# Reordering of the gate, product and high/low split steps on ScalarE and VectorE in the feed-forward stage, with the layer-norm activations spread over several steps

A Trainium2 kernel in raw Bass, reviewed for correctness before it was run.

## The reference

~~~python
import numpy as np
import jax
import jax.numpy as jnp
def _softmax(x, axis=-1):
    return jax.nn.softmax(x, axis=axis)
def _gelu(x):
    return jax.nn.gelu(x, approximate=True)
def _silu(x):
    return jax.nn.silu(x)
def _sigmoid(x):
    return jax.nn.sigmoid(x)
def _layernorm(x, axis=-1, eps=1e-05):
    m = jnp.mean(x, axis=axis, keepdims=True)
    v = jnp.var(x, axis=axis, keepdims=True)
    return (x - m) / jnp.sqrt(v + eps)
def _scatter_add(tgt, idx, src, axis=0):
    return tgt.at[idx].add(src)
def _segment_sum(src, seg, n):
    return jax.ops.segment_sum(src, seg, n)
kernel_name = 'mk_hybrid_d1_jaxref_r8_db9910'
def setup_inputs(seed: int=0):
    np.random.seed(seed)
    _w = jnp.asarray
    def _L0_attn_a_setup():
        import jax, jax.numpy as jnp
        import numpy as np
        D_MODEL = 256
        NUM_HEADS = 16
        DK = D_MODEL // NUM_HEADS
        key = jax.random.key(seed)
        kx, kq, kk, kv, ko = jax.random.split(key, 5)
        s = 1.0 / np.sqrt(D_MODEL)
        return {'x': jax.random.normal(kx, (4, 256, D_MODEL), dtype=jnp.float32), 'Wq': jax.random.normal(kq, (D_MODEL, D_MODEL), dtype=jnp.float32) * s, 'Wk': jax.random.normal(kk, (D_MODEL, D_MODEL), dtype=jnp.float32) * s, 'Wv': jax.random.normal(kv, (D_MODEL, D_MODEL), dtype=jnp.float32) * s, 'Wo': jax.random.normal(ko, (D_MODEL, D_MODEL), dtype=jnp.float32) * s}
    _L0_attn_a_in = _L0_attn_a_setup()
    def _L0_attn_b_setup():
        import jax, jax.numpy as jnp
        import numpy as np
        B, L, H, NH = (2, 256, 256, 16)
        K = H // NH
        EPS = 1e-05
        SCALE = K ** (-0.5)
        def _gla(q, k, v, g):
            def step(S, xs):
                q_t, k_t, v_t, g_t = xs
                S = jnp.exp(g_t)[:, :, None] * S + k_t[:, :, None] * v_t[:, None, :]
                o_t = jnp.einsum('bk,bkv->bv', q_t, S)
                return (S, o_t)
            S0 = jnp.zeros((q.shape[0], q.shape[2], v.shape[2]), dtype=q.dtype)
            xs = (jnp.swapaxes(q, 0, 1), jnp.swapaxes(k, 0, 1), jnp.swapaxes(v, 0, 1), jnp.swapaxes(g, 0, 1))
            _, o = jax.lax.scan(step, S0, xs)
            return jnp.swapaxes(o, 0, 1)
        key = jax.random.key(seed)
        k0, k1, k2, k3, k4 = jax.random.split(key, 5)
        std = 0.02
        return {'hidden_states': jax.random.normal(k0, (B, L, H), dtype=jnp.float32), 'Wq': jax.random.normal(k1, (K, H), dtype=jnp.float32) * std, 'Wk': jax.random.normal(k2, (K, H), dtype=jnp.float32) * std, 'Wog': jax.random.normal(k3, (H, H), dtype=jnp.float32) * std, 'Wig': jax.random.normal(k4, (H, H), dtype=jnp.float32) * std, 'g_weight': jnp.ones((H,), dtype=jnp.float32)}
    _L0_attn_b_in = _L0_attn_b_setup()
    def _L0_ffn_setup():
        import jax, jax.numpy as jnp
        import numpy as np
        HIDDEN = 256
        INTER = 1024
        COMPRESSION = 128.9
        def _n_ctrl(out_size, in_size):
            return max(16, int(out_size * in_size / COMPRESSION))
        def _catmull_rom_grid(n_ctrl, n_samples):
            t = np.linspace(0.0, n_ctrl - 1.0, n_samples, dtype=np.float64)
            i = np.clip(np.floor(t).astype(np.int64), 0, n_ctrl - 2)
            f = (t - i).astype(np.float32)
            idx = np.stack([np.clip(i + k, 0, n_ctrl - 1) for k in (-1, 0, 1, 2)], axis=0)
            return (jnp.asarray(idx.astype(np.int32)), jnp.asarray(f))
        def spline_reconstruct(control_points, out_size, in_size):
            n = out_size * in_size
            idx, f = _catmull_rom_grid(control_points.shape[0], n)
            p0, p1, p2, p3 = (control_points[idx[0]], control_points[idx[1]], control_points[idx[2]], control_points[idx[3]])
            f2 = f * f
            f3 = f2 * f
            w = 0.5 * (2.0 * p1 + (p2 - p0) * f + (2.0 * p0 - 5.0 * p1 + 4.0 * p2 - p3) * f2 + (3.0 * p1 - p0 - 3.0 * p2 + p3) * f3)
            return w.reshape(out_size, in_size)
        key = jax.random.key(seed)
        k0, k1, k2, k3 = jax.random.split(key, 4)
        hidden_states = jax.random.normal(k0, (4, 256, HIDDEN), dtype=jnp.float32)
        gate_cp = jax.random.normal(k1, (_n_ctrl(INTER, HIDDEN),), dtype=jnp.float32) * 0.02
        up_cp = jax.random.normal(k2, (_n_ctrl(INTER, HIDDEN),), dtype=jnp.float32) * 0.02
        down_cp = jax.random.normal(k3, (_n_ctrl(HIDDEN, INTER),), dtype=jnp.float32) * 0.02
        return {'hidden_states': hidden_states, 'gate_cp': gate_cp, 'up_cp': up_cp, 'down_cp': down_cp}
    _L0_ffn_in = _L0_ffn_setup()
    _d = {'L0_attn_a_x': _L0_attn_a_in['x'], 'L0_attn_a_Wq': _L0_attn_a_in['Wq'], 'L0_attn_a_Wk': _L0_attn_a_in['Wk'], 'L0_attn_a_Wv': _L0_attn_a_in['Wv'], 'L0_attn_a_Wo': _L0_attn_a_in['Wo'], 'L0_attn_b_Wq': _L0_attn_b_in['Wq'], 'L0_attn_b_Wk': _L0_attn_b_in['Wk'], 'L0_attn_b_Wog': _L0_attn_b_in['Wog'], 'L0_attn_b_Wig': _L0_attn_b_in['Wig'], 'L0_attn_b_g_weight': _L0_attn_b_in['g_weight'], 'L0_ffn_gate_cp': _L0_ffn_in['gate_cp'], 'L0_ffn_up_cp': _L0_ffn_in['up_cp'], 'L0_ffn_down_cp': _L0_ffn_in['down_cp']}
    _x0 = _d['L0_attn_a_x']
    _d['L0_attn_a_x'] = jax.random.normal(jax.random.fold_in(jax.random.key(seed), 1), (16, 256, 256), dtype=_x0.dtype)
    del _x0
    return _d
def reference(L0_attn_a_x, L0_attn_a_Wq, L0_attn_a_Wk, L0_attn_a_Wv, L0_attn_a_Wo, L0_attn_b_Wq, L0_attn_b_Wk, L0_attn_b_Wog, L0_attn_b_Wig, L0_attn_b_g_weight, L0_ffn_gate_cp, L0_ffn_up_cp, L0_ffn_down_cp):
    def _L0_attn_a_ref(x, Wq, Wk, Wv, Wo):
        import jax, jax.numpy as jnp
        import numpy as np
        D_MODEL = 256
        NUM_HEADS = 16
        DK = D_MODEL // NUM_HEADS
        B, S, D = x.shape
        H, dk = (NUM_HEADS, DK)
        q = (x @ Wq.T).reshape(B, S, H, dk).transpose(0, 2, 1, 3)
        k = (x @ Wk.T).reshape(B, S, H, dk).transpose(0, 2, 1, 3)
        v = (x @ Wv.T).reshape(B, S, H, dk).transpose(0, 2, 1, 3)
        scores = jnp.einsum('bhqd,bhkd->bhqk', q, k) / jnp.sqrt(jnp.float32(dk))
        causal = jnp.tril(jnp.ones((S, S), dtype=bool))
        scores = jnp.where(causal, scores, jnp.finfo(scores.dtype).min)
        probs = jax.nn.softmax(scores, axis=-1)
        attn = jnp.einsum('bhqk,bhkd->bhqd', probs, v)
        attn = attn.transpose(0, 2, 1, 3).reshape(B, S, D)
        return attn @ Wo.T
    def _L0_attn_b_ref(hidden_states, Wq, Wk, Wog, Wig, g_weight):
        import jax, jax.numpy as jnp
        import numpy as np
        B, L, H, NH = (2, 256, 256, 16)
        K = H // NH
        EPS = 1e-05
        SCALE = K ** (-0.5)
        def _gla(q, k, v, g):
            def step(S, xs):
                q_t, k_t, v_t, g_t = xs
                S = jnp.exp(g_t)[:, :, None] * S + k_t[:, :, None] * v_t[:, None, :]
                o_t = jnp.einsum('bk,bkv->bv', q_t, S)
                return (S, o_t)
            S0 = jnp.zeros((q.shape[0], q.shape[2], v.shape[2]), dtype=q.dtype)
            xs = (jnp.swapaxes(q, 0, 1), jnp.swapaxes(k, 0, 1), jnp.swapaxes(v, 0, 1), jnp.swapaxes(g, 0, 1))
            _, o = jax.lax.scan(step, S0, xs)
            return jnp.swapaxes(o, 0, 1)
        x = hidden_states
        q = x @ Wq.T
        k_sig = jax.nn.sigmoid(x @ Wk.T)
        q = jax.nn.silu(q) * SCALE
        gf = jax.nn.log_sigmoid(-k_sig)
        o = _gla(q, k_sig, x, gf)
        go = o @ Wog.T + x @ Wig.T
        rms = o * jax.lax.rsqrt(jnp.mean(o * o, axis=-1, keepdims=True) + EPS) * g_weight
        return rms * go * jax.nn.sigmoid(go)
    def _L0_ffn_ref(hidden_states, gate_cp, up_cp, down_cp):
        import jax, jax.numpy as jnp
        import numpy as np
        HIDDEN = 256
        INTER = 1024
        COMPRESSION = 128.9
        def _n_ctrl(out_size, in_size):
            return max(16, int(out_size * in_size / COMPRESSION))
        def _catmull_rom_grid(n_ctrl, n_samples):
            t = np.linspace(0.0, n_ctrl - 1.0, n_samples, dtype=np.float64)
            i = np.clip(np.floor(t).astype(np.int64), 0, n_ctrl - 2)
            f = (t - i).astype(np.float32)
            idx = np.stack([np.clip(i + k, 0, n_ctrl - 1) for k in (-1, 0, 1, 2)], axis=0)
            return (jnp.asarray(idx.astype(np.int32)), jnp.asarray(f))
        def spline_reconstruct(control_points, out_size, in_size):
            n = out_size * in_size
            idx, f = _catmull_rom_grid(control_points.shape[0], n)
            p0, p1, p2, p3 = (control_points[idx[0]], control_points[idx[1]], control_points[idx[2]], control_points[idx[3]])
            f2 = f * f
            f3 = f2 * f
            w = 0.5 * (2.0 * p1 + (p2 - p0) * f + (2.0 * p0 - 5.0 * p1 + 4.0 * p2 - p3) * f2 + (3.0 * p1 - p0 - 3.0 * p2 + p3) * f3)
            return w.reshape(out_size, in_size)
        gate_w = spline_reconstruct(gate_cp, INTER, HIDDEN)
        up_w = spline_reconstruct(up_cp, INTER, HIDDEN)
        down_w = spline_reconstruct(down_cp, HIDDEN, INTER)
        gate = jnp.einsum('bsh,ih->bsi', hidden_states, gate_w)
        up = jnp.einsum('bsh,ih->bsi', hidden_states, up_w)
        inter = jax.nn.silu(gate) * up
        return jnp.einsum('bsi,hi->bsh', inter, down_w)
    x = L0_attn_a_x
    x = x + _L0_attn_a_ref(_layernorm(x, axis=-1), L0_attn_a_Wq, L0_attn_a_Wk, L0_attn_a_Wv, L0_attn_a_Wo)
    x = x + _L0_ffn_ref(_layernorm(x, axis=-1), L0_ffn_gate_cp, L0_ffn_up_cp, L0_ffn_down_cp)
    x = x + _L0_attn_b_ref(_layernorm(x, axis=-1), L0_attn_b_Wq, L0_attn_b_Wk, L0_attn_b_Wog, L0_attn_b_Wig, L0_attn_b_g_weight)
    x = x + _L0_ffn_ref(_layernorm(x, axis=-1), L0_ffn_gate_cp, L0_ffn_up_cp, L0_ffn_down_cp)
    return x
_drawn_inputs = setup_inputs
def setup_inputs(seed=0):
    import zlib
    import numpy as np
    out = dict(_drawn_inputs(seed))
    spreads = {'L0_attn_b_g_weight': (1.0, 0.2)}
    factors = {'L0_attn_b_Wog': 2.934}
    for name, (base, spread) in spreads.items():
        noise = np.random.default_rng([zlib.crc32(name.encode()), seed]).standard_normal(out[name].shape)
        drawn = base * np.exp(spread * noise) if base else spread * noise
        out[name] = jnp.asarray(drawn.astype(out[name].dtype))
    for name, factor in factors.items():
        out[name] = (out[name] * factor).astype(out[name].dtype)
    return out
~~~

## The kernel before

This version passed the check below.

Parts that the change does not touch are left out, as marked.

~~~python
from contextlib import ExitStack
import numpy as np
import concourse.bass as bass
from concourse import mybir
ACT = mybir.ActivationFunctionType
ALU = mybir.AluOpType
AX = mybir.AxisListType
F32 = mybir.dt.float32
F32R = mybir.dt.float32r
BF16 = mybir.dt.bfloat16
P = 128
B = 16
S = 256
D = 256
NT = B * S // P
TB = S // P
CT = D // P
H = 16
DK = D // H
HH = 8
NP = H // 2
EPS = 1e-5
NEG = -3.0e38
INTER = 1024
MT = INTER // P
N_CTRL = 2033
WIN = 6
FRONT = 2
BACK = 3
N_CP = FRONT + N_CTRL + BACK
NF = 42
NFX = 3 * NF
NB = 14
FSTEP = P + 1
FROWS = 3 * FSTEP
KG = 16
GROUPS = (0, 16, 32, 64, 96)
CROSS = 48
NEAR = (64, 96)
GR = 112
AM = 3 * P
GROW = 2.0 ** 60
BIG = 3.0e38
LEAD = 2
LAG = 4
BEHIND = 3
WDN = D + 4
HALF = 64
K_S = 3 * DK
K_ST = K_S + 2
PR = HH // 2
# ... lines 52 to 113 left out
def build(nc, x, a_wq, a_wk, a_wv, a_wo, b_wq, b_wk, b_wog, b_wig, g_weight, cpw_in, psi_in, feat_in, mom_in,
          starts, out):
    outer = ExitStack()
    with outer:
        def sb(name, shape, dt, where=outer):
            return where.enter_context(nc.sbuf_tensor(name, shape, dt))
        sems = {}
        def sem(name):
            sems[name] = outer.enter_context(nc.semaphore(name))
            return sems[name]
        bank = [outer.enter_context(nc.psum_tensor(f"bank{n}", [P, 512], F32)) for n in range(4)]
        pair_a = outer.enter_context(nc.psum_tensor("pair_a", [P, 2, 512], F32))
        pair_b = outer.enter_context(nc.psum_tensor("pair_b", [P, 2, 512], F32))
# ... lines 127 to 129 left out
        X = sb("X", [P, NT, D], F32)
# ... lines 131 to 154 left out
        fve = sb("fve", [P, 2 * TB], F32)
        frs = sb("frs", [P, 2 * TB], F32)
        fnegm = sb("fnegm", [P, 2 * TB], F32)
        fnmr = sb("fnmr", [P, 2 * TB], F32)
        spline = sb("spline", [P, 3 * MT, D], F32)
        wnat = spline[:, 0:6 * CT, :].rearrange("p (w o) c -> p w o c", w=6)
# ... lines 161 to 167 left out
        with ExitStack() as at:
            stack = sb("stack", [P, 2, 2, PR, 2, S], F32R, at)
            wq, wk = ((sb(n + "_hi", [P, CT, D], F32R, at), sb(n + "_lo", [P, CT, D], F32R, at))
                      for n in ("wq", "wk"))
            xn = sb("xn", [P, TB, D], F32, at)
            cpw = sb("cpw", [P, 3, MT, WIN], F32, at)
            cx = sb("cx", [P, 2, MT, 3, NF], F32R, at)
# ... lines 175 to 180 left out
            V = sb("V", [P, 2, TB, H, 32], F32, at)
# ... lines 182 to 190 left out
        with ExitStack() as ft:
            stk = sb("stk", [P, 2, MT, 2 * S], F32R, ft)
            xr = sb("xr", [P, 2 * TB, D], F32, ft)
            fs = sb("fs", [P, 2, 3, 2 * S], F32R, ft)
            gact = sb("gact", [P, 2, 2 * S], F32, ft)
# ... lines 196 to 220 left out
        wdx = nc.dram_tensor("wdx", [INTER + 1, D], F32, kind="Internal").ap()
        fx = nc.dram_tensor("fx", [2, 3 * FROWS + P, 2 * S], F32, kind="Internal").ap()
# ... lines 223 to 262 left out
        N_STACK = 6
        a_stk = [counted(f"a_stk{h}", 16 * N_STACK) for h in range(2)]
        a_md = [counted(f"a_md{h}", 64) for h in range(2)]
        passed_dve, passed_pool = sem("passed_dve"), sem("passed_pool")
        passed_act, passed_sp = sem("passed_act"), sem("passed_sp")
        s_out = sem("out_stored")
        def ffn_semaphores():
# ... lines 270 to 273 left out
            f.xl, f.ml = own("xl", CT), own("ml", 1)
            f.up, f.il, f.res = own("up", MT), own("il", MT), own("res", 2)
            f.dve = [f.bn, f.mv, f.nm, f.ve, f.xl, f.ml, f.up, f.il, f.res]
            f.rs, f.mr = own("rs", 1), own("mr", 1)
            f.pool = [f.rs, f.mr]
            f.xn, f.xh, f.mh = own("xn", 4), own("xh", CT), own("mh", 1)
            f.si, f.ih = own("si", MT), own("ih", MT)
            f.act = [f.xn, f.xh, f.mh, f.si, f.ih]
            f.xT, f.mp = own("xT", CT), own("mp", 1)
            f.gp, f.upp, f.dp = own("gp", MT), own("upp", MT), own("dp", MT + 1)
            f.pe = [f.xT, f.mp, f.gp, f.upp, f.dp]
            f.xw, f.mw, f.ld = own("xw", 64), own("mw", 32), own("ld", 16 * MT)
            f.sp = [f.xw, f.mw, f.ld]
            return f
        f_ = ffn_semaphores()
        def gla_semaphores():
# ... lines 290 to 295 left out
            f.dve = [f.bn, f.mv, f.nm, f.ve, f.xl, f.sf, f.rc, f.sb, f.qd, f.kd, f.am, f.vs]
            f.rs, f.mr = own("rs"), own("mr")
            f.rr, f.mu, f.res = own("rr"), own("mu", 2), own("res")
            f.pool = [f.rs, f.mr, f.rr, f.mu, f.res]
            f.xn, f.xh, f.gh, f.qs, f.kt, f.ks = own("xn", 2), own("xh"), own("gh"), own("qs"), own("kt"), own("ks")
            f.dt, f.de = own("dt"), own("de")
            f.wh, f.sq, f.rm, f.gs = own("wh"), own("sq", 2), own("rm", 2), own("gs")
            f.act = [f.xn, f.xh, f.gh, f.qs, f.kt, f.ks, f.dt, f.de, f.wh, f.sq, f.rm, f.gs]
            f.xT, f.qk, f.xw, f.ap, f.gi, f.o = own("xT"), own("qk"), own("xw"), own("ap"), own("gi"), own("o", 2)
            f.pe = [f.xT, f.qk, f.xw, f.ap, f.gi, f.o]
            return f
        g_ = gla_semaphores()
        def lead(eng, owned):
            for s in owned:
                eng.sem_inc(s, LEAD * per[s.name])
        def upto(s, b, k):
            return per[s.name] * (b + LEAD) + k
# ... lines 313 to 329 left out
        PAIRS = B // 2
        READY = (4, 7, 10)
# ... lines 332 to 356 left out
        def _(sp):
# ... lines 358 to 368 left out
            def stack_half(b, u, h, after_use=True):
                sp.wait_ge(a_qkh, upto(a_qkh, b, h + 1))
                sp.sem_inc(passed_sp, 1)
                sp.wait_ge(a_qkl, upto(a_qkl, b, h + 1))
                sp.sem_inc(passed_sp, 1)
                if after_use:
                    sp.wait_ge(a_stp, upto(a_stp, b - 2, 4 * h + 4))
# ... lines 376 to 408 left out
            def period(b, j, u, prev=True, nxt=True, nxt2=True, nxt3=True):
                if not isinstance(b, int) or b < B - 4:
                    ahead = bass.ds(TB * (b + 4), TB)
                    sp.dma_start(X[:, ahead, :], x_t[:, ahead, :]).then_inc(s_x[3], 16)
                max_rows(b, u, 1)
# ... lines 414 to 465 left out
            def store(g):
                sp.wait_ge(f_.res, upto(f_.res, g + PAIRS, 2))
                sp.dma_start(out_t[:, bass.ds(2 * TB * g, 2 * TB), :],
                             X[:, bass.ds(2 * TB * g, 2 * TB), :]).then_inc(s_out, 16)
            def load_gla_constants():
                sp.wait_ge(a_res, upto(a_res, B - 1, 1))
# ... lines 472 to 498 left out
        def _(pool):
# ... lines 500 to 521 left out
            def mask(b, p):
                pool.wait_ge(a_e, upto(a_e, b, p + 1))
                pool.sem_inc(passed_pool, 1)
                diag = prob[:, p % 4, :, 0:2 * P].rearrange("p h (t q) -> p h t q", t=2)
                pool.affine_select(out=diag, in_=diag, compare_op=ALU.is_ge, fill=0.0, base=0,
# ... lines 527 to 566 left out
            def ffn(base):
                def rstd4(g):
                    pool.wait_ge(f_.ve, upto(f_.ve, base + g, 1))
                    pool.wait_ge(f_.xn, upto(f_.xn, base + g - 1, 4))
                    pool.tensor_tensor(frs[:, :], fve[:, :], half_neg[:, :], ALU.pow).then_inc(f_.rs, 1)
                    pool.wait_ge(f_.rs, upto(f_.rs, base + g, 1))
                    pool.tensor_tensor(fnmr[:, :], fnegm[:, :], frs[:, :], ALU.mult).then_inc(f_.mr, 1)
                def period(g, u, prev=True, nxt=True, nxt2=True, nxt3=True):
                    if nxt3:
                        rstd4(g + 3)
                return rstd4, run_pairs(period)
            def g_rstd(n, u):
                pool.wait_ge(g_.ve, upto(g_.ve, n, 1))
                pool.tensor_tensor(rs[:, u, :], ve[:, u, :], half_neg[:, 0:TB], ALU.pow).then_inc(g_.rs, 1)
                pool.wait_ge(g_.rs, upto(g_.rs, n, 1))
                pool.tensor_tensor(nmr[:, u, :], negm[:, u, :], rs[:, u, :], ALU.mult).then_inc(g_.mr, 1)
            def g_rr(n):
                pool.wait_ge(g_.vs, upto(g_.vs, n, 1))
# ... lines 585 to 590 left out
            def g_residual(n):
# ... lines 592 to 594 left out
                pool.wait_ge(g_.mu, upto(g_.mu, n, 2))
                pool.sem_inc(passed_pool, 1)
                tok = X[:, bass.ds(TB * n, TB), :]
                pool.tensor_tensor(tok, tok, rms, ALU.add).then_inc(g_.res, 1)
            def gla():
# ... lines 600 to 633 left out
        def _(pe):
# ... lines 635 to 649 left out
            def turn_x(b, u):
                pe.wait_ge(a_xn, upto(a_xn, b, 2))
                for c in range(CT):
                    for t in range(TB):
                        i = pe.transpose(bank_t[:, S * c + P * t:S * c + P * t + P], xn[:, t, P * c:P * c + P], ident[:, :])
                i.then_inc(a_xT, 1)
            def proj_qk(b, u, h):
# ... lines 657 to 886 left out
            def ffn(base, tail, first):
                def turn_in(g, c, dst):
                    pe.wait_ge(f_.xn, upto(f_.xn, base + g, 4))
                    for t in range(2 * TB):
                        i = pe.transpose(dst[:, P * t:P * t + P], xr[:, t, P * c:P * c + P],
                                         ident[:, :])
                    i.then_inc(f_.xT, 1)
                def moments(g, dst):
                    pe.wait_ge(s_moml, 1)
# ... lines 896 to 900 left out
                def down(g, m):
                    pe.wait_ge(f_.il, upto(f_.il, base + g, m + 1))
                    for t in range(2 * TB):
                        if m == 0 and t % TB == 0:
# ... lines 905 to 912 left out
                def period(g, u, prev=True, nxt=True, nxt2=True, nxt3=True):
                    for m in range(MT):
# ... lines 915 to 922 left out
                        if not prev:
                            first(m)
                        if m == BEHIND and nxt2:
                            moments(g + 2, bank_t)
                        if m == MT - 1 and nxt3:
                            pe.wait_ge(f_.ml, upto(f_.ml, base + g + 2, 1))
                            turn_in(g + 3, 0, bank_t)
                            turn_in(g + 3, 1, bank_p)
                        if m >= BEHIND or prev:
                            down(g if m >= BEHIND else g - 1, (m - BEHIND) % MT)
                        if not nxt:
                            tail(m)
                def run():
                    run_pairs(period)(pe)
                    for m in range(MT - BEHIND, MT):
                        down(PAIRS - 1, m)
                return turn_in, moments, run
            def g_turn(n, u, dst=bank_t):
                pe.wait_ge(g_.xn, upto(g_.xn, n, 2))
                pe.wait_ge(g_.xl, upto(g_.xl, n - 1, 1))
                for c in range(CT):
                    for t in range(TB):
                        i = pe.transpose(dst[:, S * c + P * t:S * c + P * t + P], gx[u][:, t, P * c:P * c + P],
                                         ident[:, :])
                i.then_inc(g_.xT, 1)
            def g_project(n, u):
                pe.wait_ge(g_.xl, upto(g_.xl, n, 1))
# ... lines 950 to 1036 left out
            def last_output_used(m):
                if m == BEHIND:
                    pe.wait_ge(g_.rm, upto(g_.rm, B - 1, 2))
                    pe.wait_ge(g_.gs, upto(g_.gs, B - 1, 1))
            def last_attention(m):
# ... lines 1042 to 1046 left out
                if m == 2:
                    pe.wait_ge(a_res, upto(a_res, B - 2, 1))
                    proj_out(B - 1)
                if m == BEHIND:
                    pe.wait_ge(s_wdl, 4)
                if m == MT - 1:
# ... lines 1053 to 1065 left out
        def _(act):
# ... lines 1067 to 1095 left out
            def exps(b, p):
                act.wait_ge(a_stp, upto(a_stp, b, p + 1))
                act.wait_ge(a_pv, upto(a_pv, b, p - 3))
                act.activation(prob[:, p % 4], pair_a[:, :, P:4 * P], ACT.Exp,
                               scale=DK ** -0.5).then_inc(a_e, 1)
            def copy_o(b, h):
                act.wait_ge(a_pv, upto(a_pv, b, 4 * h + 4))
# ... lines 1103 to 1135 left out
            def high_down(n):
                act.wait_ge(s_wd, 256)
                rows = slice(2 * n, 2 * n + 2)
                act.activation(wd_hi[:, rows, :], wd_lo[:, rows, :].bitcast(F32), ACT.Copy).then_inc(s_wdh, 1)
            act.wait_ge(s_const, 5)
            for b in range(2):
                copy_xT(b, b, False)
                copy_qk(b, 0, b > 0)
                copy_qk(b, 1, b > 0)
                if b == 0:
                    copy_v(0, 0)
                if b == 1:
                    high_factors(0)
                    high_factors(1)
            def period(b, j, u, prev=True, nxt=True, nxt2=True, nxt3=True):
                for p in range(NP):
                    exps(b, p)
                    if isinstance(b, int) and b == 0:
                        if p < 4:
                            store_factors(p)
                        if p > 5:
                            store_down(p - 6)
                    if isinstance(b, int) and b == 1 and p < 2:
                        spread_rows(2 * p)
                        spread_rows(2 * p + 1)
                    if isinstance(b, int) and b == 1 and p == 4:
                        act.wait_ge(s_mom, 16)
                        act.activation(mom_hi[:, :, :], mom[:, :, :], ACT.Copy).then_inc(s_momh, 1)
                    if p == 7 and nxt2 and not nxt3:
                        f1_normalise(0)
                    if nxt and not nxt2:
                        if p in (2, 3):
                            f1_high_x(0, p - 2, (bank_t, bank_p)[p - 2])
                        if p == 5:
                            f1_high_moments(0, bank_p)
                        if p == 6:
                            f1_normalise(1)
                    if not nxt:
                        if p in (1, 7):
                            for c in range(CT):
                                f1_high_x(1 + p // 4, c, pair_b[:, c, :])
                        if p == 3:
                            f1_high_moments(1, pair_b[:, 0, :])
                        if p == 4:
                            f1_normalise(2)
                        if p in (2, 4, 6, 7):
                            high_down((p - 1) // 2)
                    if p == 0:
                        if prev:
                            copy_o(b - 1, 1)
                    if p == 2 and nxt2:
                        copy_xT(b + 2, u)
                    if p == 3:
                        if nxt2:
                            copy_qk(b + 2, 0)
                        if prev:
                            copy_att(b - 1)
                    if p == 4:
                        copy_o(b, 0)
                        if nxt:
                            copy_v(b + 1, 1 - u)
                    if p == 5 and nxt2:
                        copy_qk(b + 2, 1)
            attention = period
            def ffn(base, tail, first):
                def normalise4(g):
                    act.wait_ge(f_.mr, upto(f_.mr, base + g, 1))
                    act.wait_ge(f_.xT, upto(f_.xT, base + g - 1, CT))
                    act.sem_inc(passed_act, 1)
                    for t in range(2 * TB):
                        act.activation(xr[:, t, :], X[:, bass.ds(2 * TB * g + t, 1), :], ACT.Identity,
                                       bias=fnmr[:, t:t + 1], scale=frs[:, t:t + 1]).then_inc(f_.xn, 1)
                def high_x(g, c, src):
                    act.wait_ge(f_.xT, upto(f_.xT, base + g, c + 1))
                    act.wait_ge(f_.xw, upto(f_.xw, base + g - 1, 64))
                    act.activation(fs[:, 0, c, :], src[:, :], ACT.Copy).then_inc(f_.xh, 1)
                def high_moments(g, src):
                    act.wait_ge(f_.mp, upto(f_.mp, base + g, 1))
                    act.wait_ge(f_.mw, upto(f_.mw, base + g - 1, 32))
                    act.activation(fs[:, 0, CT, :], src[:, :], ACT.Copy).then_inc(f_.mh, 1)
                def silu(g, m):
                    act.wait_ge(f_.gp, upto(f_.gp, base + g, m + 1))
                    act.wait_ge(f_.up, upto(f_.up, base + g, m - 1))
                    act.activation(gact[:, m % 2, :], pair_a[:, m % 2, :], ACT.Silu).then_inc(f_.si, 1)
                def high_inner(g, m):
                    act.wait_ge(f_.up, upto(f_.up, base + g, m + 1))
                    if m < LAG:
                        act.wait_ge(f_.dp, upto(f_.dp, base + g - 1, m + 1 + MT - LAG + (m == LAG - 1)))
                    else:
                        act.wait_ge(f_.dp, upto(f_.dp, base + g, m + 1 - LAG))
                    act.activation(in_hi[:, m % LAG, :], inter[:, m % 2, :], ACT.Copy).then_inc(f_.ih, 1)
                def period(g, u, prev=True, nxt=True, nxt2=True, nxt3=True):
                    for m in range(MT):
                        if not prev:
                            first(m)
                        if m or prev:
                            high_inner(g if m else g - 1, (m - 1) % MT)
                        silu(g, m)
                        if m == BEHIND and nxt2:
                            high_moments(g + 2, bank_t)
                        if m == 5 and nxt3:
                            normalise4(g + 3)
                        if m == MT - 1 and nxt3:
                            high_x(g + 3, 0, bank_t)
                            high_x(g + 3, 1, bank_p)
                        if not nxt:
                            tail(m)
                def run():
                    run_pairs(period)(act)
                    high_inner(PAIRS - 1, MT - 1)
                return normalise4, high_x, high_moments, run
            def g_high_turned(n, u, src=bank_t):
                act.wait_ge(g_.xT, upto(g_.xT, n, 1))
                act.wait_ge(g_.gi, upto(g_.gi, n - 2, 1))
                act.activation(gT_hi[:, u], src[:, :].rearrange("p (c t) -> p c t", c=CT),
                               ACT.Copy).then_inc(g_.xh, 1)
            def g_high_x(n, u):
                act.wait_ge(g_.xn, upto(g_.xn, n, 2))
                act.wait_ge(g_.o, upto(g_.o, n - 2, 2))
                act.activation(val[:, u, :, 0:D], gx[u], ACT.Copy).then_inc(g_.gh, 1)
            def g_norm(n, u):
                act.wait_ge(g_.mr, upto(g_.mr, n, 1))
                act.wait_ge(g_.xT, upto(g_.xT, n - 2, 1))
                act.wait_ge(g_.gh, upto(g_.gh, n - 2, 1))
                act.sem_inc(passed_act, 1)
                for t in range(TB):
                    act.activation(gx[u][:, t, :], X[:, bass.ds(TB * n + t, 1), :], ACT.Identity,
                                   bias=nmr[:, u, t:t + 1], scale=rs[:, u, t:t + 1]).then_inc(g_.xn, 1)
            def g_activate(n, u):
                g_project_used(n, u)
                g_decay_tanh(n, u)
                g_decays(n, u)
            def g_project_used(n, u):
                act.wait_ge(g_.qk, upto(g_.qk, n, 1))
                act.wait_ge(g_.kd, upto(g_.kd, n - 2, 1))
                act.activation(kt, bank_p[0:GR, S:2 * S], ACT.Tanh, scale=0.5).then_inc(g_.kt, 1)
                act.activation(qs[:, u], bank_p[0:GR, 0:S], ACT.Silu).then_inc(g_.qs, 1)
            def g_decay_tanh(n, u):
                act.wait_ge(g_.kt, upto(g_.kt, n, 1))
                act.activation(dt, kt, ACT.Tanh, bias=quarter[0:GR, :], scale=0.25).then_inc(g_.dt, 1)
                act.activation(ks[:, u], kt, ACT.Copy, bias=0.5 * KG ** -0.5, scale=0.5 * KG ** -0.5).then_inc(g_.ks, 1)
            def g_decays(n, u):
                act.wait_ge(g_.dt, upto(g_.dt, n, 1))
                for rows, cut in (((0, 32), P), ((32, CROSS), 0), ((NEAR[0], GR), 64)):
                    to, of = dec[rows[0]:rows[1], u], dt[rows[0]:rows[1]]
                    if cut:
                        to, of = (v.rearrange("p (w s) -> p w s", s=cut)[:, :, 1:] for v in (to, of))
                    i = act.activation(to, of, ACT.Copy, bias=0.5, scale=-0.5)
                i.then_inc(g_.de, 1)
            def g_high_values(n, u):
                act.wait_ge(g_.xw, upto(g_.xw, n, 1))
                act.wait_ge(g_.o, upto(g_.o, n - 2, 2))
                act.activation(val[:, u, :, D:2 * D], pair_a[:, 1, :].rearrange("p (t c) -> p t c", t=TB),
                               ACT.Copy).then_inc(g_.wh, 1)
            def g_squares(n, u):
                act.wait_ge(g_.vs, upto(g_.vs, n - 1, 1))
                for q in range(TB):
                    act.wait_ge(g_.o, upto(g_.o, n, q + 1))
                    if q:
                        act.wait_ge(g_.sq, upto(g_.sq, n, 1))
                    else:
                        act.wait_ge(g_.sq, upto(g_.sq, n - 1, 2))
                    act.activation(junk[:, :], out_bank(u, q)[:, 0:D], ACT.Square,
                                   accum_out=ssq[:, q:q + 1]).then_inc(g_.sq, 1)
            def g_gate(n, u):
                act.wait_ge(g_.mu, upto(g_.mu, n - 1, 2))
                for q in range(TB):
                    i = act.activation(gact_o[:, q, :], out_bank(u, q)[:, D:2 * D], ACT.Silu)
                i.then_inc(g_.gs, 1)
            def g_normalise(n, u):
                act.wait_ge(g_.rr, upto(g_.rr, n, 1))
                act.wait_ge(g_.res, upto(g_.res, n - 1, 1))
                for q in range(TB):
                    act.activation(rms[:, q, :], out_bank(u, q)[:, 0:D], ACT.Copy,
                                   scale=rr[:, q:q + 1]).then_inc(g_.rm, 1)
            def gla():
                g_high_x(0, 0)
# ... lines 1313 to 1370 left out
        def _(dve):
# ... lines 1372 to 1376 left out
            def stats(b, u):
                for t in range(TB):
                    dve.bn_stats(st[:, u, t, :], X[:, bass.ds(TB * b + t, 1), :]).then_inc(a_bn, 1)
                dve.wait_ge(a_bn, upto(a_bn, b, TB))
                dve.sem_inc(passed_dve, 1)
                for t in range(TB):
                    dve.bn_aggr(mv[:, u, t, :], st[:, u, t, :]).then_inc(a_mv, 1)
                dve.wait_ge(a_mv, upto(a_mv, b, 2))
                dve.tensor_scalar(ve[:, u, :], mv[:, u, :, 1], EPS, None, ALU.add).then_inc(a_ve, 1)
            def normalise(b, u):
                dve.wait_ge(a_rs, upto(a_rs, b, 1))
                dve.wait_ge(a_xT, upto(a_xT, b - 1, 1))
                for t in range(TB):
                    dve.tensor_scalar(xn[:, t, :], X[:, bass.ds(TB * b + t, 1), :], mv[:, u, t, 0:1],
                                      rs[:, u, t:t + 1], ALU.subtract, ALU.mult).then_inc(a_xn, 1)
            def low_weights(n):
# ... lines 1393 to 1455 left out
            def residual(b):
                dve.wait_ge(a_y, upto(a_y, b, 1))
                tok = X[:, bass.ds(TB * b, TB), :]
                dve.tensor_tensor(tok, bank_p[:, :].rearrange("p (t c) -> p t c", t=TB), tok,
                                  ALU.add).then_inc(a_res, 1)
# ... lines 1461 to 1515 left out
                    if p == 7 and prev:
                        residual(b - 1)
                    if p == 5 and nxt:
                        split_max(b + 1, 0)
                    if nxt2 and p == 5:
                        low_qk(b + 2, 1)
                    if nxt and not nxt2:
                        if p in (2, 3):
                            f1_low_x(0, p - 2, (bank_t, bank_p)[p - 2])
                        if p == 4:
                            f1_stats(1)
                        if p == 5:
                            f1_low_moments(0, bank_p)
                    if p == 4 and nxt2 and not nxt3:
                        dve.wait_ge(a_res, upto(a_res, 5, 1))
                        f1_stats(0)
                    if isinstance(b, int) and b == 1 and p == 5:
                        dve.wait_ge(s_momh, 1)
                        dve.tensor_tensor(mom_lo[:, :, :], mom[:, :, :], mom_hi[:, :, :].bitcast(F32),
                                          ALU.subtract).then_inc(s_moml, 1)
                    if not nxt:
                        if p in (1, 7):
                            for c in range(CT):
                                f1_low_x(1 + p // 4, c, pair_b[:, c, :])
                        if p == 3:
                            f1_low_moments(1, pair_b[:, 0, :])
                        if p == 0:
                            f1_stats(2)
                        if p in (2, 4, 6, 7):
                            low_down((p - 1) // 2)
            attention = period
            def low_down(n):
                dve.wait_ge(s_wdh, n + 1)
                rows = slice(2 * n, 2 * n + 2)
                dve.tensor_tensor(wd_lo[:, rows, :], wd_lo[:, rows, :].bitcast(F32), wd_hi[:, rows, :].bitcast(F32),
                                  ALU.subtract).then_inc(s_wdl, 1)
            def ffn(base, tail, first, late):
                def stats2(g, h):
                    for t in range(TB * h, TB * h + TB):
                        dve.bn_stats(fst[:, t, :], X[:, bass.ds(2 * TB * g + t, 1), :]).then_inc(f_.bn, 1)
                def mean_rest(g):
                    dve.wait_ge(f_.bn, upto(f_.bn, base + g, 4))
                    dve.sem_inc(passed_dve, 1)
                    for t in range(2 * TB):
                        dve.bn_aggr(fmv[:, t, :], fst[:, t, :]).then_inc(f_.mv, 1)
                    dve.wait_ge(f_.mv, upto(f_.mv, base + g, 4))
                    dve.wait_ge(f_.mr, upto(f_.mr, base + g - 1, 1))
                    dve.tensor_scalar(fnegm[:, :], fmv[:, :, 0], -1.0, None, ALU.mult).then_inc(f_.nm, 1)
                    dve.tensor_scalar(fve[:, :], fmv[:, :, 1], EPS, None, ALU.add).then_inc(f_.ve, 1)
                def stats4(g):
                    stats2(g, 0)
                    stats2(g, 1)
                    mean_rest(g)
                def low_x(g, c, src):
                    dve.wait_ge(f_.xh, upto(f_.xh, base + g, c + 1))
                    dve.tensor_tensor(fs[:, 1, c, :], src[:, :], fs[:, 0, c, :].bitcast(F32),
                                      ALU.subtract).then_inc(f_.xl, 1)
                def low_moments(g, src):
                    dve.wait_ge(f_.mh, upto(f_.mh, base + g, 1))
                    dve.tensor_tensor(fs[:, 1, CT, :], src[:, :], fs[:, 0, CT, :].bitcast(F32),
                                      ALU.subtract).then_inc(f_.ml, 1)
                def gated(g, m):
                    dve.wait_ge(f_.upp, upto(f_.upp, base + g, m + 1))
                    dve.wait_ge(f_.si, upto(f_.si, base + g, m + 1))
                    dve.wait_ge(f_.ih, upto(f_.ih, base + g, m - 1))
                    dve.tensor_tensor(inter[:, m % 2, :], gact[:, m % 2, :], pair_b[:, m % 2, :],
                                      ALU.mult).then_inc(f_.up, 1)
                def low_inner(g, m):
                    dve.wait_ge(f_.ih, upto(f_.ih, base + g, m + 1))
                    dve.tensor_tensor(in_lo[:, m % LAG, :], inter[:, m % 2, :], in_hi[:, m % LAG, :].bitcast(F32),
                                      ALU.subtract).then_inc(f_.il, 1)
                def residual2(g, h):
                    dve.wait_ge(f_.dp, upto(f_.dp, base + g, MT + h))
                    tok = X[:, bass.ds(2 * TB * g + TB * h, TB), :]
                    dve.tensor_tensor(tok, (bank_o, bank_y)[h][:, :].rearrange("p (t c) -> p t c", t=TB), tok,
                                      ALU.add).then_inc(f_.res, 1)
                def period(g, u, prev=True, nxt=True, nxt2=True, nxt3=True):
                    for m in range(MT):
                        if not prev:
                            first(m)
                        if m == BEHIND - 1 and prev:
                            residual2(g - 1, 0)
                            residual2(g - 1, 1)
                        if m or prev:
                            low_inner(g if m else g - 1, (m - 1) % MT)
                        gated(g, m)
                        if m == BEHIND and nxt2:
                            low_moments(g + 2, bank_t)
                        if nxt3:
                            if m < 2:
                                stats2(g + 3, m)
                            if m == 2:
                                mean_rest(g + 3)
                        if m == MT - 1 and nxt3:
                            low_x(g + 3, 0, bank_t)
                            low_x(g + 3, 1, bank_p)
                        if not nxt:
                            tail(m)
                def run():
                    run_pairs(period)(dve)
                    low_inner(PAIRS - 1, MT - 1)
                    late()
                    residual2(PAIRS - 1, 0)
                    residual2(PAIRS - 1, 1)
                return stats4, stats2, mean_rest, low_x, low_moments, run
            def g_stats(n, u):
                for t in range(TB):
                    dve.bn_stats(st[:, u, t, :], X[:, bass.ds(TB * n + t, 1), :]).then_inc(g_.bn, 1)
                dve.wait_ge(g_.bn, upto(g_.bn, n, TB))
                dve.sem_inc(passed_dve, 1)
                for t in range(TB):
                    dve.bn_aggr(mv[:, u, t, :], st[:, u, t, :]).then_inc(g_.mv, 1)
                dve.wait_ge(g_.mv, upto(g_.mv, n, TB))
                dve.tensor_scalar(negm[:, u, :], mv[:, u, :, 0], -1.0, None, ALU.mult).then_inc(g_.nm, 1)
                dve.tensor_scalar(ve[:, u, :], mv[:, u, :, 1], EPS, None, ALU.add).then_inc(g_.ve, 1)
            def g_low_turned(n, u, src=bank_t):
                dve.wait_ge(g_.xh, upto(g_.xh, n, 1))
                dve.wait_ge(g_.gi, upto(g_.gi, n - 2, 1))
                dve.tensor_tensor(gT_lo[:, u], src[:, :].rearrange("p (c t) -> p c t", c=CT),
                                  gT_hi[:, u].bitcast(F32), ALU.subtract).then_inc(g_.xl, 1)
            def g_scans(n, u):
                dve.wait_ge(g_.de, upto(g_.de, n, 1))
                dve.wait_ge(g_.kd, upto(g_.kd, n - 1, 1))
                dve.tensor_tensor_scan(fq, dec[:, u], win[:, 0], 0.0, ALU.mult, ALU.add).then_inc(g_.sf, 1)
                dve.tensor_tensor_scan(fk[0:CROSS, S - 2::-1], win[0:CROSS, 1, S - 2::-1], dec[0:CROSS, u, S - 1:0:-1],
                                       0.0, ALU.add, ALU.mult).then_inc(g_.sb, 1)
            def g_decayed(n, u):
                dve.wait_ge(g_.sf, upto(g_.sf, n, 1))
                for h in range(2):
                    near = slice(NEAR[h], NEAR[h] + KG)
                    f, t = (v[near].rearrange("p (t h s) -> p h t s", h=2, s=64)[:, h] for v in (fk, fq))
                    i = dve.reciprocal(f, t)
                i.then_inc(g_.rc, 1)
                dve.wait_ge(g_.qs, upto(g_.qs, n, 1))
                dve.wait_ge(g_.ap, upto(g_.ap, n - 1, 1))
                dve.tensor_tensor(qk[:, 0], qs[:, u], fq, ALU.mult).then_inc(g_.qd, 1)
                dve.wait_ge(g_.sb, upto(g_.sb, n, 1))
                dve.wait_ge(g_.ks, upto(g_.ks, n, 1))
                dve.wait_ge(g_.rc, upto(g_.rc, n, 1))
                dve.tensor_tensor(qk[:, 1], ks[:, u], fk, ALU.mult).then_inc(g_.kd, 1)
            def g_masked(n):
                dve.wait_ge(g_.ap, upto(g_.ap, n, 1))
                dve.wait_ge(g_.o, upto(g_.o, n - 1, 2))
                dve.scalar_tensor_tensor(out=am, in0=pair_a[:, 0, 0:AM], scalar=BIG, in1=causal01[:, :], op0=ALU.min,
                                         op1=ALU.mult).then_inc(g_.am, 1)
            def g_mean_square(n):
                dve.wait_ge(g_.sq, upto(g_.sq, n, 2))
                dve.wait_ge(g_.rr, upto(g_.rr, n - 1, 1))
                dve.tensor_scalar(vs[:, :], ssq[:, :], 1.0 / D, EPS, ALU.mult, ALU.add).then_inc(g_.vs, 1)
            def first_decays():
                dve.wait_ge(s_gload, 32)
# ... lines 1667 to 1695 left out
            def gla_start(m):
# ... lines 1697 to 1701 left out
                if m == 2:
                    dve.wait_ge(g_.xn, upto(g_.xn, 0, 2))
                    g_stats(2, 0)
                if m == 3:
# ... lines 1706 to 1708 left out
            def last_residual(m):
                if m == 0:
                    dve.wait_ge(g_.res, upto(g_.res, B - 3, 1))
                if m == BEHIND:
                    dve.wait_ge(g_.res, upto(g_.res, B - 1, 1))
            def last_attention(m):
# ... lines 1715 to 1728 left out
def kernel(**inputs):
# ... lines 1730 to 1748 left out
    args = [nc.dram_tensor(n, a.shape, mybir.dt.from_np(a.dtype), kind="ExternalInput").ap()
            for n, a in arrays.items()]
    result = nc.dram_tensor("result", (B, S, D), F32, kind="ExternalOutput").ap()
# ... lines 1752 to 1754 left out
~~~

## The change

In each feed-forward step ScalarE now runs the SiLU of block m before rounding the high part of block m-1, and VectorE runs the gated product of block m before the low part of block m-1. ScalarE then no longer waits for the product of block m-1 before it starts the SiLU of block m, and VectorE no longer waits for the high part of block m-1 before the product of block m. The four normalising activations for the pair three ahead are issued one per step from step 3 to step 6, so they no longer form one burst at step 5. A wait on `f_.il` in `gated` protects the two-slot `inter` buffer under the new order.

~~~diff
--- before.py
+++ after.py
@@ -1197,15 +1197,18 @@
                     if p == 5 and nxt2:
                         copy_qk(b + 2, 1)
             attention = period
             def ffn(base, tail, first):
+                def normalise_tile(g, t):
+                    if t == 0:
+                        act.wait_ge(f_.mr, upto(f_.mr, base + g, 1))
+                        act.wait_ge(f_.xT, upto(f_.xT, base + g - 1, CT))
+                        act.sem_inc(passed_act, 1)
+                    act.activation(xr[:, t, :], X[:, bass.ds(2 * TB * g + t, 1), :], ACT.Identity,
+                                   bias=fnmr[:, t:t + 1], scale=frs[:, t:t + 1]).then_inc(f_.xn, 1)
                 def normalise4(g):
-                    act.wait_ge(f_.mr, upto(f_.mr, base + g, 1))
-                    act.wait_ge(f_.xT, upto(f_.xT, base + g - 1, CT))
-                    act.sem_inc(passed_act, 1)
                     for t in range(2 * TB):
-                        act.activation(xr[:, t, :], X[:, bass.ds(2 * TB * g + t, 1), :], ACT.Identity,
-                                       bias=fnmr[:, t:t + 1], scale=frs[:, t:t + 1]).then_inc(f_.xn, 1)
+                        normalise_tile(g, t)
                 def high_x(g, c, src):
                     act.wait_ge(f_.xT, upto(f_.xT, base + g, c + 1))
                     act.wait_ge(f_.xw, upto(f_.xw, base + g - 1, 64))
                     act.activation(fs[:, 0, c, :], src[:, :], ACT.Copy).then_inc(f_.xh, 1)
@@ -1227,15 +1230,15 @@
                 def period(g, u, prev=True, nxt=True, nxt2=True, nxt3=True):
                     for m in range(MT):
                         if not prev:
                             first(m)
+                        silu(g, m)
                         if m or prev:
                             high_inner(g if m else g - 1, (m - 1) % MT)
-                        silu(g, m)
                         if m == BEHIND and nxt2:
                             high_moments(g + 2, bank_t)
-                        if m == 5 and nxt3:
-                            normalise4(g + 3)
+                        if BEHIND <= m < BEHIND + 2 * TB and nxt3:
+                            normalise_tile(g + 3, m - BEHIND)
                         if m == MT - 1 and nxt3:
                             high_x(g + 3, 0, bank_t)
                             high_x(g + 3, 1, bank_p)
                         if not nxt:
@@ -1577,8 +1580,9 @@
                 def gated(g, m):
                     dve.wait_ge(f_.upp, upto(f_.upp, base + g, m + 1))
                     dve.wait_ge(f_.si, upto(f_.si, base + g, m + 1))
                     dve.wait_ge(f_.ih, upto(f_.ih, base + g, m - 1))
+                    dve.wait_ge(f_.il, upto(f_.il, base + g, m - 1))
                     dve.tensor_tensor(inter[:, m % 2, :], gact[:, m % 2, :], pair_b[:, m % 2, :],
                                       ALU.mult).then_inc(f_.up, 1)
                 def low_inner(g, m):
                     dve.wait_ge(f_.ih, upto(f_.ih, base + g, m + 1))
@@ -1595,11 +1599,11 @@
                             first(m)
                         if m == BEHIND - 1 and prev:
                             residual2(g - 1, 0)
                             residual2(g - 1, 1)
+                        gated(g, m)
                         if m or prev:
                             low_inner(g if m else g - 1, (m - 1) % MT)
-                        gated(g, m)
                         if m == BEHIND and nxt2:
                             low_moments(g + 2, bank_t)
                         if nxt3:
                             if m < 2:
~~~

## The check

The check is the build for the chip, then a run in the instruction-level simulator with its race detector on. The run must end, and the outputs must be finite and agree with the reference within bounds. The ways it can end:

A. it passes
B. a data race: two accesses to the same memory (SBUF, PSUM or DRAM) that nothing orders, a PSUM bank conflict among them
C. a semaphore race: a wait that different increments can meet, or an increment or clear that is not ordered with a wait and can change what the wait sees
D. deadlock or hang: instructions wait on each other for ever, whether the build finds the cycle, the simulator stops, or the run times out
E. NaN or inf turns up in an output or on the way
F. wrong values: finite, but they differ from the reference by more than the check allows
G. a read of memory that was never written or still holds another tile's data, or an access out of bounds
H. the build refuses the kernel: no space, an operand or instruction that the hardware rules do not allow, or a check of the builder such as low-precision accumulation
I. the chip stops the program with an error

## The review, before the run

**`inter` (two slots), the riskiest buffer.** `gated(g, m)` writes `inter[:, m % 2, :]`. Its last readers are `high_inner(m-2)` on ScalarE and `low_inner(m-2)` on VectorE.
- The ScalarE reader is closed by `f_.ih >= m - 1`.
- In the old order the VectorE reader was covered indirectly. `low_inner(m-1)` stood in front of `gated(m)`, and its `ih` wait led back through `gated(m-1)`, which follows `low_inner(m-2)`.
- In the new order `low_inner(m-2)` directly precedes `gated(m)`, and `ih >= m - 1` leads back only to `gated(m-2)`. The Trainium skill ("VectorE: DVE Perf Modes") says the pipeline drain does not make a same-engine read-after-write safe, so program order alone is weak ground here too.
- The added `dve.wait_ge(f_.il, upto(f_.il, base + g, m - 1))` closes it.

**Counts for that wait.** `il` has 8 increments per period.
- g=0, m=0 in the first pass asks for 8·2-1=15, and the lead gives 16.
- m=1 asks for 16, met.
- For later g, m=0 needs `low_inner(g-1, 6)`, the last user of slot 0. m=1 needs `low_inner(g-1, 7)`, issued just before.
- For m=2, `low_inner(0)` is issued at step 1. The wait never names an instruction that comes after it.
- The second pass starts at 16+64=80=8·(8+2). The final `low_inner(PAIRS-1, 7)` in `run` completes the count.

**`gact`.** `silu(m)` waits `f_.up >= m - 1`, so `gated(m-2)` has released the slot. Safe.

**`in_hi`, `in_lo` (four slots).** `high_inner` keeps its `f_.dp` waits, and `down` needs `il`, so PE and VectorE readers of the slot are done. `low_inner` follows through `ih`. Safe.

**`pair_a`, `pair_b`.** `si` and `up` are still attached to the instructions that read these banks. No new pair of engines shares a bank.

**Deadlock.** There are two new edges: `silu(m)` before `high_inner(m-1)`, and `gated(m)` before `low_inner(m-1)`.
- `silu(m)` needs `gp(m)`. By then PE has passed down block m-4, which needs `low_inner(m-4)` and, for block 0, also both halves of the previous pair's `residual2`.
- `low_inner(m-1)` is first needed by PE at step m+2.
- At the period boundary, `low_inner(g-1, 7)` feeds PE's down at step 2 and then `residual2`. It is issued at step 0 after `gated(g, 0)`, which needs only step-0 products and `high_inner(g-1, 6)` and `low_inner(g-1, 6)` from step 7 of the previous period.
- `high_inner(g, 3)` at step 4 needs the previous pair's last down, which PE does at step 2.
- `first(m)` still precedes both halves of a step and `tail(m)` still follows both. Their predecessor sets are unchanged.

**Normalisation from step 3.** Tile 0 waits for `mr(g+3)`.
- VectorE issues `mean_rest(g+3)` at step 2. That needs `low_inner(1)`, which ScalarE has fed at its own step 2. Pool then runs `rstd4`.
- For g of 1 or more, `xT(g+2)` comes from step 7 of the previous period, and for g=0 from before the pass.
- In the second pass Pool must first finish the last GLA residual. PE's `last_output_used(3)` waits for `rm` and `gs` before the moments, and ScalarE passes `high_moments` before tile 0. The inputs to that residual therefore already exist.
- Tiles 1 to 3 inherit the wait in ScalarE's order.
- Pool's next overwrite of `frs`/`fnmr` and PE's `turn_in` both wait for `xn` to reach 4. Step 6 supplies the fourth, before `turn_in` at step 7.

**Shapes, numerics.** Operands and arithmetic are identical. Tile indices run 0 to 3 exactly once, and `nxt3` limits the pair to 7.

**Least trusted place.** `silu(0, 1)` no longer follows `gated(0, 0)` at the start of each pass. If `gact` slot 1 lies over a late-used buffer of the preceding stage, an indirect ordering is lost. Part of the allocation is not shown. Slot 0 never had that ordering, and the `gp` wait carries PE's history. By the visible sizes, the slot begins on the tail of `cx`, a spline set-up buffer.

Chances: A 88%, B 5%, C 1%, D 3%, E 0.5%, F 1%, G 0.5%, H 1%, I 0%.
Forecast: A

## The result

The version passed the check.

## An earlier try

An earlier version of this change failed with a data race:

~~~text
RaceCondition: Single-core race (core 0)
WRITE(inter) without proper synchronization with prior op READ(inter) which is DVE instruction #577, but this WRITE is only synchronized with DVE instructions through #575.
Prior Instruction I-10119 : DVE TensorTensor wait:S[f_ih]>=17 out=[dt.float32r@in_lo_set:[[2048, 128], [1, 512]]] in=[dt.float32@inter_set:[[1024, 128], [1, 512]], dt.float32@in_hi_set:[[2048, 128], [1, 512]]] op=AluOpType.subtract  update:S[f_il]++1
Current Instruction I-10128 : DVE TensorTensor wait:S[f_ih]>=17 out=[dt.float32@inter_set:[[1024, 128], [1, 512]]] in=[dt.float32@gact_set:[[1024, 128], [1, 512]], dt.float32@pair_b_set:[[1024, 128], [1, 512]]] op=AluOpType.mult  update:S[f_up]++1
~~~

From that version to this one:

~~~diff
--- before.py
+++ after.py
@@ -1575,18 +1575,19 @@
                                       ALU.subtract).then_inc(f_.xl, 1)
                 def low_moments(g, src):
                     dve.wait_ge(f_.mh, upto(f_.mh, base + g, 1))
                     dve.tensor_tensor(fs[:, 1, CT, :], src[:, :], fs[:, 0, CT, :].bitcast(F32),
                                       ALU.subtract).then_inc(f_.ml, 1)
                 def gated(g, m):
                     dve.wait_ge(f_.upp, upto(f_.upp, base + g, m + 1))
                     dve.wait_ge(f_.si, upto(f_.si, base + g, m + 1))
                     dve.wait_ge(f_.ih, upto(f_.ih, base + g, m - 1))
+                    dve.wait_ge(f_.il, upto(f_.il, base + g, m - 1))
                     dve.tensor_tensor(inter[:, m % 2, :], gact[:, m % 2, :], pair_b[:, m % 2, :],
                                       ALU.mult).then_inc(f_.up, 1)
                 def low_inner(g, m):
                     dve.wait_ge(f_.ih, upto(f_.ih, base + g, m + 1))
                     dve.tensor_tensor(in_lo[:, m % LAG, :], inter[:, m % 2, :], in_hi[:, m % LAG, :].bitcast(F32),
                                       ALU.subtract).then_inc(f_.il, 1)
                 def residual2(g, h):
                     dve.wait_ge(f_.dp, upto(f_.dp, base + g, MT + h))
                     tok = X[:, bass.ds(2 * TB * g + TB * h, TB), :]
~~~

## Which parts matter

Each of these was run through the same check:

- the change without its part at lines 1231 to 1237 (from `if m or prev:`) of the kernel before: passed the check
- the change without its part at lines 1581 to 1581 (from `dve.tensor_tensor(inter[:, m % 2, :], gact[:, m % 2, :], pair_b[:, m %`) of the kernel before: failed with a data race ("RaceCondition: Single-core race (core 0) / WRITE(inter) without proper synchronization with prior op READ(inter) which is DVE instruction #577, but this WRITE is only synchronized with DVE instructions through #575. / Prior Instruction I-10119 : DVE TensorTensor wait:S[f_ih]>=17 out=[dt.float32r@in_lo_set:[[2048, 128], [1, 512]]] in=[dt.float32@inter_set:[[1024, 128], [1, 512]], dt.float32@in_hi_set:[[2048, 128], [1, 512]]] op=AluOpType.subtract  update:S[f_il]++1")

## Why

**The half-product buffer `inter`.** It has two slots. `gated(g, m)` writes `inter[:, m % 2, :]`, and its last readers are `high_inner(m-2)` on ScalarE and `low_inner(m-2)` on VectorE. The wait `f_.ih >= m - 1` covers the first reader.

In the old VectorE order, `low_inner(m-1)` stood before `gated(m)`. Its wait on `f_.ih` reached `high_inner(m-1)`, which waits for `gated(m-1)`, and `gated(m-1)` came after `low_inner(m-2)`. That chain covered the second reader without naming it.

With `gated(g, m)` moved ahead, `low_inner(m-2)` is the last use of `inter` before the write, and the `ih` wait reaches back only to `gated(m-2)`. The chain is gone. The added line restores the order directly: `dve.wait_ge(f_.il, upto(f_.il, base + g, m - 1))`.

**The runs decide this.** The earlier try lacked the line and failed with a race on `inter`. The run with only that part left out failed with the same report.

Its trip can be counted, taking eight increments per period and a lead of two periods. `low_inner` waits for 8·(0+2)+0+1 = 17 at pair 0, m=0. `gated` waits for 8·(0+2)+2-1 = 17 at pair 0, m=2. Both use slot 0. The two instructions carry the same `S[f_ih]>=17`, so that wait could not order one after the other.

**The count of the new wait.** It must name `low_inner(m-2)`, which is issued one step earlier. Had it asked for `m` instead of `m - 1`, it would name `low_inner(m-1)`. In code order the waiter `gated(m)` comes first and the holder `low_inner(m-1)` follows it on the same engine, so VectorE would wait for itself. At pair 0, m=1 that value is 17 against a lead of 16. Not run.

**`gact`.** `silu` keeps `act.wait_ge(f_.up, upto(f_.up, base + g, m - 1))`, so `gated(m-2)` has read the slot. The reordering on ScalarE does not touch that wait.

**`in_hi` and `in_lo`.** `high_inner` keeps its `f_.dp` waits. `down` waits on `f_.il`, so a finished `down(m-4)` also means `low_inner(m-4)` has read `in_hi`. `low_inner(m)` writes `in_lo` only after `high_inner(m)`.

**Normalisation in four steps.** Tile 0 carries the waits on `f_.mr` and `f_.xT`, and tiles 1 to 3 follow it in ScalarE's order. The guard `BEHIND <= m < BEHIND + 2 * TB` gives m = 3 to 6, one tile each, four increments of `f_.xn`. Pool overwrites `frs` and `fnmr` only after `upto(f_.xn, base + g - 1, 4)`. `turn_in` also waits for 4 and is issued at m = 7, one step after the last tile. A start one step earlier would put tile 0 in the same step as `mean_rest(g + 3)`, and a start one step later would put the fourth increment in the step of `turn_in` itself. Neither was run.

**The ScalarE part.** The run without the part at lines 1231 to 1237, which holds both the SiLU swap and the spread of the normalisation, also passed. The VectorE order with the `f_.il` wait therefore passes the check under either ScalarE schedule.

**Not settled.** No run moves the SiLU or the normalisation alone. Part of the allocation is left out, so the overlap of `gact` with an earlier stage's buffers can be judged only by the pass itself. No timing is shown.

## On a chip

The pass does not show that the new order is any faster on a chip, nor that the missing wait would have given wrong values there; nothing shown measures either. The Trainium skill ("VectorE: DVE Perf Modes") reports stale same-engine read-after-write on VectorE, but the hazard here is a write after a read, which that page does not measure.

## The review in hindsight

The review was right, and the deciding step was the one on `inter`: "in the new order `low_inner(m-2)` directly precedes `gated(m)`, and `ih >= m - 1` leads back only to `gated(m-2)`". It saw that the old order had covered the second reader only indirectly, and that the added `f_.il` wait replaces that cover. The earlier try and the left-out part confirm exactly this. It then checked that the wait's count never names a later instruction, which closes the hang.

One support is stretched. The review cites the skill's measured read-after-write hazard for a case that is a write after a read. The race report, not that page, is what shows that program order alone was not accepted.

Its least trusted place, the start of `gact` slot 1 over an earlier buffer, did not show a fault. It rests on allocation that is not shown in full.

## What to carry to other kernels

When two instructions of one engine are swapped in a software pipeline, list every reader of each rotating buffer and find the wait that covers it. A reader on the same engine may have been covered only through another engine's semaphore chain that the swap cuts, and on VectorE the race detector does not accept program order in its place. Name that reader's own semaphore, with a count that refers to an instruction already issued.
